# A change to a kernel

A Trainium2 kernel in Tile for eight cores. Each change is traced through the code before it is run; then its result is given, and at the end why.

## The inputs

From the reference program:

~~~python
kernel_name = 'mk_decoder_postln_d1_seqx_r8_0bb897'
~~~

The reference program's inputs, by name, type and shape, before any split over the cores:

~~~text
x: bfloat16 [8, 256, 128]
ctx_1024: bfloat16 [8, 1601, 128]
L0_attn_Wq: bfloat16 [128, 128]
L0_attn_Wk: bfloat16 [128, 128]
L0_attn_Wv: bfloat16 [128, 128]
L0_attn_Wp: bfloat16 [128, 128]
L0_attn_pos_emb_k: bfloat16 [256, 8]
L0_xattn_Wq: bfloat16 [128, 128]
L0_xattn_Wk: bfloat16 [128, 128]
L0_xattn_Wv: bfloat16 [128, 128]
L0_xattn_Wo: bfloat16 [128, 128]
L0_ffn_Wr: bfloat16 [128, 8]
L0_ffn_W1: bfloat16 [8, 128, 512]
L0_ffn_W2: bfloat16 [8, 512, 128]
~~~

## The kernel

This version passes the check below.

~~~python
from concourse import mybir
import concourse.bass as bass
from concourse.libnrt import PhysicalAddress, get_dma_mask_from_physical, logical_to_physical_core_id
BF = mybir.dt.bfloat16
F32 = mybir.dt.float32
F16 = mybir.dt.float16
U32 = mybir.dt.uint32
AF = mybir.ActivationFunctionType
OP = mybir.AluOpType
AX = mybir.AxisListType
PSUM = bass.MemoryType.PSUM
END = object()
GROUP = [list(range(8))]
C = 128
NCH = 2
NB = C // 16
NKT = 13
PREP = (1, 1, 1, 1, 1, 0, 1, 1, 1, 0, 1, 0, 0, 0, 0, 0, 1, 1, 0, 0, 2)
NEXT = (0, 0, 0, 0, 0, 0, 0, 0, 0, 0, 1, 0, 1, 0, 1, 1, 1, 1, 2, 1, 0)
EARLY = 3
SC = 1.0 / (8.0 ** 0.5)
_DBG = False
def input_shard_spec():
    s = ("core_a", "core_b", "hbm")
    return {"x": (s, None, None), "ctx_1024": (s, None, None)}
def kernel(tc, ins, outs):
    nc = tc.nc
    with tc.tile_pool(name="cp", bufs=1) as cp, tc.tile_pool(
        name="wp", bufs=2
    ) as wp, tc.tile_pool(
        name="big", bufs=3, space=PSUM
    ) as pbig, tc.tile_pool(name="ms", bufs=1, space=PSUM) as pms, tc.tile_pool(
        name="ac", bufs=1, space=PSUM
    ) as pac:
        with tc.manual_schedule(engines={mybir.EngineType.PE}):
            _body(tc, nc, ins, outs, cp, wp, pbig, pms, pac)
def _body(tc, nc, ins, outs, cp, wp, pbig, pms, pac):
    V, S, G, T = nc.vector, nc.scalar, nc.gpsimd, nc.tensor
    def dump(name, ap):
        if _DBG:
            d = nc.dram_tensor("dbg_" + name, list(ap.shape), ap.dtype)
            nc.sync.dma_start(out=d[:], in_=ap)
    def load(eng, n, src, shape):
        t = cp.tile(shape, BF, name=n)
        eng.dma_start(out=t[:], in_=src)
        return t
    x_tok = load(nc.sync, "x_tok", ins["x"][0].rearrange("(c p) d -> p c d", p=C), [C, NCH, 128])
    wq = load(nc.scalar, "wq", ins["L0_attn_Wq"][:, :], [128, 128])
    wk = load(nc.sync, "wk", ins["L0_attn_Wk"][:, :], [128, 128])
    posn = load(nc.scalar, "posn", ins["L0_attn_pos_emb_k"].rearrange("(t p) d -> p t d", p=128), [128, 2, 8])
    wv = load(nc.sync, "wv", ins["L0_attn_Wv"][:, :], [128, 128])
    ctx = cp.tile([128, NKT, 128], BF, name="ctx")
    cin = ins["ctx_1024"][0]
    nc.sync.dma_start(out=ctx[:, 0:12, :], in_=cin[0:1536, :].rearrange("(p k) d -> p k d", p=128))
    xk = load(nc.scalar, "xk", ins["L0_xattn_Wk"][:, :], [128, 128])
    nc.sync.dma_start(out=ctx[0:65, 12, :], in_=cin[1536:1601, :])
    xv = load(nc.sync, "xv", ins["L0_xattn_Wv"][:, :], [128, 128])
    wr = load(nc.sync, "wr", ins["L0_ffn_Wr"][:, :], [128, 8])
    warm = cp.tile([128, 512], BF, name="warm")
    V.memset(warm[:], 0.0)
    tab = cp.tile([1, 8], F32, name="tab")
    S.activation(tab[:], warm[0:1, 0:8], AF.Exp)
    pwm = pac.tile([128, 512], F32, name="pwm", tag="acc")
    def spin(n):
        for _ in range(n):
            T.matmul(pwm[:], warm[:, 0:128], warm[:], start=True, stop=True)
    idb = cp.tile([128, 128], BF, name="idb")
    idf = cp.tile([128, 128], F32, name="idf")
    idh = cp.tile([128, 128], F16, name="idh")
    G.memset(idf[:], 1.0)
    G.affine_select(out=idf[:], in_=idf[:], pattern=[[-1, 128]], compare_op=OP.is_equal, fill=0.0, base=0, channel_multiplier=1)
    V.tensor_copy(idb[:], idf[:])
    r4 = cp.tile([8, 4, 32], BF, name="r4")
    G.memset(r4[:], 1.0)
    G.affine_select(out=r4[:], in_=r4[:], pattern=[[-8, 4], [1, 32]], compare_op=OP.is_equal, fill=0.0, base=0, channel_multiplier=-1)
    mj = cp.tile([128, 16], F32, name="mj")
    G.memset(mj[:], SC)
    G.affine_select(out=mj[:], in_=mj[:], pattern=[[8, 16]], compare_op=OP.is_ge, fill=0.0, base=-120, channel_multiplier=1)
    G.affine_select(out=mj[:], in_=mj[:], pattern=[[-8, 16]], compare_op=OP.is_ge, fill=0.0, base=127, channel_multiplier=-1)
    m16 = cp.tile([128, 16], F32, name="m16")
    G.memset(m16[:], 1.0)
    G.affine_select(out=m16[:], in_=m16[:], pattern=[[-8, 16]], compare_op=OP.is_ge, fill=0.0, base=0, channel_multiplier=1)
    G.affine_select(out=m16[:], in_=m16[:], pattern=[[8, 16]], compare_op=OP.is_ge, fill=0.0, base=7, channel_multiplier=-1)
    mh = cp.tile([128, 8, 16], BF, name="mh")
    V.tensor_tensor(out=mh[:], in0=m16[:, 0:8].unsqueeze(2).broadcast_to([128, 8, 16]), in1=m16[:, 8:16].unsqueeze(2).broadcast_to([128, 8, 16]), op=OP.add)
    WqS = cp.tile([128, 4, 4, 8, 4], BF, name="WqS")
    xq = load(nc.gpsimd, "xq", ins["L0_xattn_Wq"][:, :], [128, 128])
    wp_ = load(nc.gpsimd, "wp_", ins["L0_attn_Wp"][:, :], [128, 128])
    xo = load(nc.gpsimd, "xo", ins["L0_xattn_Wo"][:, :], [128, 128])
    G.memset(WqS[:], 0.0)
    vs = cp.tile([128, 2, 16, 17], BF, name="vs")
    G.memset(vs[:, :, :, 16:17], 1.0)
    v2 = cp.tile([128, NKT, 16, 9], BF, name="v2")
    G.memset(v2[:, :, :, 8:9], 1.0)
    epsc = cp.tile([C, 1], F32, name="epsc")
    G.memset(epsc[:], -0.5)
    spin(4)
    xT = cp.tile([128, 256], BF, name="xT")
    px = pms.tile([128, 256], BF, name="px", tag="ms")
    for c in range(NCH):
        T.transpose(px[:, c * C:(c + 1) * C], x_tok[:, c, :], idb[:])
    V.tensor_copy(xT[:], px[:])
    pw = pbig.tile([128, 3, 128], BF, name="pw", tag="big")
    T.transpose(pw[:, 0, :], wq[:], idb[:])
    WqT = cp.tile([128, 128], BF, name="WqT")
    V.tensor_copy(WqT[:], pw[:, 0, :])
    wqR = cp.tile([128, 16, 16, 8], BF, name="wqR")
    for g in range(2):
        V.tensor_copy(wqR[:, g * 8:g * 8 + 8], WqT[:, g * 64:g * 64 + 64].rearrange("p (h d) -> p h d", d=8).unsqueeze(2).broadcast_to([128, 8, 16, 8]))
    eT = cp.tile([8, 512], BF, name="eT")
    ptx = cp.tile([128, 496], BF, name="ptx")
    kh = cp.tile([128, 256], BF, name="kh")
    kl = cp.tile([128, 256], BF, name="kl")
    WkT = cp.tile([128, 128], BF, name="WkT")
    WvT = cp.tile([128, 128], BF, name="WvT")
    V.tensor_copy(idh[:], idf[:])
    def prefix():
        T.transpose(pw[:, 1, :], wk[:], idb[:])
        S.copy(WkT[:], pw[:, 1, :])
        pet = pac.tile([8, 256], BF, name="pet", tag="acc")
        for t in range(2):
            T.transpose(pet[:, t * 128:(t + 1) * 128], posn[:, t, :], idb[:])
        for o, n, i0 in ((127, 128, 128), (255, 128, 0), (0, 127, -128), (383, 128, -127)):
            src = pet[:, i0:i0 + n] if i0 >= 0 else pet[:, -i0:1 - i0].broadcast_to([8, n])
            S.activation(eT[:, o:o + n], src, AF.Copy, scale=2.0)
        pk = pms.tile([128, 256], F32, name="pk", tag="ms")
        T.matmul(pk[:], WkT[:], xT[:], start=True, stop=True)
        S.copy(kh[:], pk[:])
        V.tensor_tensor(out=kl[:], in0=pk[:], in1=kh[:], op=OP.subtract)
        yield
        pp = pac.tile([128, 496], F32, name="pp", tag="acc")
        for k in range(4):
            for g in range(4):
                jr = 4 * g + k
                T.matmul(pp[32 * g:32 * g + 32, :], r4[:, k, :], eT[:, jr:jr + 496], start=(k == 0), stop=(k == 3), skip_group_check=True, tile_position=(0, 32 * g))
        S.copy(ptx[:], pp[:])
        yield
    def late_consts():
        negm = cp.tile([128, 1], F32, name="negm")
        V.tensor_reduce(out=negm[:], in_=idf[:, 1:128:4], axis=AX.X, op=OP.add, negate=True)
        tri = cp.tile([C, C], BF, name="tri")
        G.memset(tri[:], 1.0)
        G.affine_select(out=tri[:], in_=tri[:], pattern=[[1, C]], compare_op=OP.is_ge, fill=0.0, base=0, channel_multiplier=-1)
        ones = cp.tile([C, C], BF, name="ones")
        G.memset(ones[:], 1.0)
        iot = cp.tile([C, 8], F32, name="iot")
        G.iota(iot[:], pattern=[[1, 8]], base=0, channel_multiplier=0, allow_small_or_imprecise_dtypes=True)
        rlt = cp.tile([8, 8, 8], F32, name="rlt")
        G.memset(rlt[:], 1.0)
        G.affine_select(out=rlt[:], in_=rlt[:], pattern=[[1, 8], [-1, 8]], compare_op=OP.is_gt, fill=0.0, base=0, channel_multiplier=0)
        pid = G.partition_id()
        before = cp.tile([8, 8], F32, name="before")
        G.tensor_copy(before[:], rlt[:].rearrange("a p r -> a (p r)")[:, bass.ds(pid * 8, 8)])
        return negm, tri, ones, iot, before
    negm, tri, ones, iot, before = late_consts()
    WF = cp.tile([128, 2, 128], F32, name="WF")
    wrF = cp.tile([128, 8], F32, name="wrF")
    ctxT = cp.tile([128, NKT * 128], BF, name="ctxT")
    NK = 1536 + 65
    kS = cp.tile([128, 4, NK], BF, name="kS")
    onek = cp.tile([32, NK], BF, name="onek")
    G.memset(onek[:], 1.0)
    kT = [cp.tile([128, 1024], BF, name="kTa"), cp.tile([128, NK - 1024], BF, name="kTb")]
    XkT = cp.tile([128, 128], BF, name="XkT")
    XvT = cp.tile([128, 128], BF, name="XvT")
    XqT = cp.tile([128, 128], BF, name="XqT")
    km = cp.tile([128, 7], F32, name="km")
    w12 = []
    def prep():
        pw = pac.tile([128, 6, 128], BF, name="pw2", tag="acc")
        T.transpose(pw[:, 0, :], xk[:], idb[:])
        T.transpose(pw[:, 1, :], xv[:], idb[:])
        T.transpose(pw[:, 5, :], wv[:], idb[:])
        S.copy(XkT[:], pw[:, 0, :])
        pc = pbig.tile([128, 1024], BF, name="pc", tag="big")
        for kt in range(8):
            T.transpose(pc[:, kt * 128:kt * 128 + 128], ctx[:, kt, :], idb[:])
        S.copy(ctxT[:, 0:1024], pc[:])
        yield
        pc = pms.tile([128, NK - 1024], BF, name="pc1", tag="ms")
        for kt in range(8, NKT):
            m = 128 if kt < 12 else 65
            T.transpose(pc[:, (kt % 8) * 128:(kt % 8) * 128 + m], ctx[0:m, kt, :], idb[0:m, 0:m])
        S.copy(ctxT[:, 1024:NK], pc[:])
        S.copy(XvT[:], pw[:, 1, :])
        S.copy(WvT[:], pw[:, 5, :])
        yield
        for half in range(2):
            o, n = (0, 1024) if half == 0 else (1024, NK - 1024)
            pq = pbig.tile([128, 1024], F32, name="pq", tag="big")
            for a in range(0, n, 512):
                b = min(n, a + 512)
                T.matmul(pq[:, a:b], XkT[:], ctxT[:, o + a:o + b], start=True, stop=True)
            S.copy(kT[half][:], pq[:, 0:n])
            for c in range(4):
                for t in range(2):
                    (nc.sync if t else nc.gpsimd).dma_start(out=kS[t:128:4, c, o:o + n], in_=kT[half][32 * c:32 * c + 32, :])
            yield
        for t in range(2, 4):
            nc.sync.dma_start(out=kS[t:128:4, :, :], in_=onek[:].unsqueeze(1).broadcast_to([32, 4, NK]))
        w12.append(load(nc.sync, "w1", ins["L0_ffn_W1"].rearrange("e d f -> d e f"), [128, 8, 512]))
        w12.append(load(nc.sync, "w2", ins["L0_ffn_W2"].rearrange("e (t f) d -> f e t d", f=128), [128, 8, 4, 128]))
        pv = pms.tile([128, 2, 128], F32, name="pv", tag="ms")
        for t in range(2):
            T.matmul(pv[:, t, :], xT[:, t * 128:(t + 1) * 128], WvT[:], start=True, stop=True)
        pvr = pv[:].rearrange("p t (h d) -> p t h d", d=8)
        S.copy(vs[:, :, :, 0:8], pvr)
        V.tensor_tensor(out=vs[:, :, :, 8:16], in0=pvr, in1=vs[:, :, :, 0:8], op=OP.subtract)
        yield
        T.transpose(pw[:, 2, :], xq[:], idb[:])
        T.transpose(pw[:, 3, :], wp_[:], idb[:])
        T.transpose(pw[:, 4, :], xo[:], idb[:])
        for u in range(2):
            S.copy(WqS[:, :, :, :, u], pw[:, 2, :].rearrange("p (c r d) -> p c r d", c=4, d=8))
        S.copy(XqT[:], pw[:, 2, :])
        S.copy(WF[:], pw[:, 3:5, :])
        G.tensor_copy(wrF[:], wr[:])
        yield
        for k0 in range(0, NKT, 4):
            nk = min(4, NKT - k0)
            m = 128 if nk == 4 else 65
            pq = pbig.tile([128, 4, 128], F32, name="pqv", tag="big")
            for k in range(nk):
                T.matmul(pq[0:m, k, :], ctxT[:, (k0 + k) * 128:(k0 + k) * 128 + m], XvT[:], start=True, stop=True)
            if k0 == 4:
                for j, part in enumerate([kT[0][:, 256 * a:256 * a + 256] for a in range(4)] + [kT[1][:, 0:289], kT[1][:, 289:577], km[:, 0:6]]):
                    V.tensor_reduce(out=km[:, j:j + 1], in_=part, axis=AX.X, op=OP.max, apply_absolute_value=True)
            S.copy(v2[0:m, k0:k0 + nk, :, 0:8], pq[0:m, 0:nk, :].rearrange("p k (h d) -> p k h d", d=8))
            yield
    unsafe = [cp.tile([1, 1], mybir.dt.int32, name=f"unsafe_{i}") for i in range(NCH)]
    accs = [None] * NCH
    crossing = []
    x1 = [cp.tile([C, 128], F32, name=f"x1_{i}") for i in range(NCH)]
    qS = [cp.tile([128, 4, C], BF, name=f"qS_{i}") for i in range(NCH)]
    x2 = [cp.tile([C, 128], F32, name=f"x2_{i}") for i in range(NCH)]
    oh = cp.tile([C, NCH, 8], BF, name="oh")
    ohf = cp.tile([C, NCH, 8], F32, name="ohf")
    x22 = [cp.tile([C, 128], F32, name=f"x22_{i}") for i in range(NCH)]
    ohT = cp.tile([8, NCH, C], F32, name="ohT")
    lim = cp.tile([C, NCH], F32, name="lim")
    fo = [cp.tile([C, 128], F32, name=f"fo_{i}") for i in range(NCH)]
    call = cp.tile([8, 8, 1], F32, name="call")
    land = cp.tile([C, NCH, 8, 128], BF, name="land")
    mine = [cp.tile([C, 128], BF, name=f"mine_{i}") for i in range(NCH)]
    G.memset(land[:], 0.0)
    def layernorm(dst, src):
        st = wp.tile([C, 6], F32, name="bnst")
        mv = wp.tile([C, 2], F32, name="bnmv")
        rs = wp.tile([C, 1], F32, name="bnrs")
        V.bn_stats(out=st[:], in_=src)
        V.bn_aggr(out=mv[:], in_=st[:])
        V.tensor_scalar(out=rs[:], in0=mv[:, 1:2], scalar1=1e-5, scalar2=None, op0=OP.add)
        G.tensor_tensor(out=rs[:], in0=rs[:], in1=epsc[:], op=OP.pow)
        V.tensor_scalar(out=dst, in0=src, scalar1=mv[:, 0:1], scalar2=rs[:], op0=OP.subtract, op1=OP.mult)
    def attn_out(pa, k, res, dst, sp=0):
        rd = wp.tile([C, 16], F32, name=f"rd{k}")
        V.reciprocal(out=rd[:], in_=pa[:, :, 8 if k else 16])
        rb = rd[:].unsqueeze(2).broadcast_to([C, 16, 8])
        y = wp.tile([C, 16, 8], F32, name=f"y{k}")
        if k == 0:
            V.tensor_reduce(out=y[:], in_=pa[:, :, 0:16].rearrange("p h (u d) -> p h d u", u=2), axis=AX.X, op=OP.add)
            V.tensor_tensor(out=y[:], in0=y[:], in1=rb, op=OP.mult)
        else:
            V.tensor_tensor(out=y[:], in0=pa[:, :, 0:8], in1=rb, op=OP.mult)
        hot(2 * sp)
        yield
        pyt = pms.tile([128, C], F32, name="pyt", tag="ms")
        T.transpose(pyt[:], y[:].rearrange("p h d -> p (h d)"), idf[:])
        yT = wp.tile([128, C], F32, name=f"yT{k}")
        V.tensor_copy(yT[:], pyt[:])
        hot(sp)
        yield
        pr = pms.tile([C, 128], F32, name="pr", tag="ms")
        T.matmul(pr[:], yT[:], WF[:, k, :], start=True, stop=True)
        hot(6 * sp)
        xr = wp.tile([C, 128], F32, name=f"xr{k}")
        V.tensor_tensor(out=xr[:], in0=pr[:], in1=res, op=OP.add)
        layernorm(dst, xr[:])
    def self_chunk(i):
        cs = slice(i * C, (i + 1) * C)
        HB = NB // 2
        qb = [wp.tile([128, HB, 16, 16], F16, name=f"qb{z}") for z in range(2)]
        qm = [wp.tile([128, 2, HB, 8, 16], BF, name=f"qm{z}") for z in range(2)]
        pq = pms.tile([128, C], F32, name="pqs", tag="ms")
        T.matmul(pq[:], WqT[:], xT[:, cs], start=True, stop=True)
        qh = wp.tile([128, C], BF, name="qh")
        ql = wp.tile([128, C], BF, name="ql")
        V.tensor_scalar(out=qh[:], in0=pq[:], scalar1=SC, scalar2=None, op0=OP.mult)
        V.scalar_tensor_tensor(out=ql[:], in0=pq[:], scalar=SC, in1=qh[:], op0=OP.mult, op1=OP.subtract)
        def mask_q(z):
            for u, q in enumerate((qh, ql)):
                (G if i else V).tensor_tensor(
                    out=qm[z][:, u],
                    in0=q[:, z * 64:z * 64 + 64].rearrange("p (b j) -> p b j", j=16).unsqueeze(2).broadcast_to([128, HB, 8, 16]),
                    in1=mh[:].unsqueeze(1).broadcast_to([128, HB, 8, 16]),
                    op=OP.mult,
                )
        def mask_qb(z, h0, n, src):
            V.tensor_tensor(
                out=qb[z][:, :, h0:h0 + n, :].rearrange("p b h j -> p h b j"),
                in0=src[:, :, z * 64:z * 64 + 64].rearrange("p h (b j) -> p h b j", j=16),
                in1=mj[:].unsqueeze(1).unsqueeze(1).broadcast_to([128, n, HB, 16]),
                op=OP.mult,
            )
        mask_q(0)
        yield
        for g in range(2):
            pqb = pbig.tile([128, 8, C], F32, name="pqb", tag="big")
            for h in range(8):
                T.matmul(pqb[:, h, :], wqR[:, g * 8 + h].rearrange("p j d -> p (j d)"), xT[:, cs], start=True, stop=True)
            for z in range(2):
                mask_qb(z, g * 8, 8, pqb)
            yield
        mask_q(1)
        et = wp.tile([128, 2, 16, C], F16, name="et")
        def flip(u, e):
            pt = (pms if (i == 0 and u < 3) or crossing else pbig).tile([128, 2, 2, 2, 128], F16, name="pt", tag="ms" if (i == 0 and u < 3) or crossing else "big")
            for t in range(2):
                for b2 in range(2):
                    for hh in range(2):
                        T.transpose(pt[:, t, b2, hh, :], e[:, hh, b2, t * 128:(t + 1) * 128], idh[:])
            ev = et[:].rearrange("p t h (b j) -> p t b h j", j=16)
            for t in range(2):
                V.tensor_copy(ev[:, t, u * 2:u * 2 + 2], pt[:, t].rearrange("p b g (h j) -> p b (g h) j", j=16))
        prev = None
        for u in range(NB // 2):
            pbt = pbig.tile([128, 2, 2, 256], F32, name="pb0", tag="big")
            pb = [pbt[:, 0], pbt[:, 1]]
            for b2 in range(2):
                b = u * 2 + b2
                s0 = i * C + b * 16
                for hh in range(2):
                    T.matmul(pb[hh][:, b2, :], qb[b // HB][:, b % HB, hh * 8:hh * 8 + 8, :].rearrange("p h j -> p (h j)"), ptx[:, 240 - s0:496 - s0], start=(b2 == 0), stop=False, skip_group_check=True)
            yield
            for b2 in range(2):
                b = u * 2 + b2
                for k, (qi, kk) in enumerate(((0, kh), (1, kh), (0, kl))):
                    for hh in range(2):
                        p = slice(hh * 64, hh * 64 + 64)
                        T.matmul(pb[hh][:, b2, :], qm[b // HB][p, qi, b % HB].rearrange("p h j -> p (h j)"), kk[p, :], start=False, stop=(k == 2), skip_group_check=True)
            e = wp.tile([128, 2, 2, 256], F16, name="e")
            mx = [wp.tile([128, 2], F32, name=f"mx{hh}") for hh in range(2)]
            for hh in range(2):
                V.tensor_reduce(out=mx[hh][:], in_=pb[hh], axis=AX.X, op=OP.max, negate=True)
            for hh in range(2):
                for b2 in range(2):
                    S.activation(e[:, hh, b2, :], pb[hh][:, b2, :], AF.Exp, bias=mx[hh][:, b2:b2 + 1])
            yield
            if prev is not None:
                flip(*prev)
                yield
            prev = (u, e)
        flip(*prev)
        yield
        if crossing:
            yield
        pa = pms.tile([C, 16, 17], F32, name="pa", tag="ms")
        for h in range(16):
            for t in range(2):
                T.matmul(pa[:, h, :], et[:, t, h, :], vs[:, t, h, :], start=(t == 0 and h == 0), stop=(t == 1), skip_group_check=True)
        yield
        for _ in attn_out(pa, 0, x_tok[:, i, :], x1[i][:]):
            yield
            if crossing:
                yield
        yield
        if crossing:
            yield
        px1 = pms.tile([128, C], F32, name="px1", tag="ms")
        T.transpose(px1[:], x1[i][:], idf[0:C, 0:C])
        x1T = wp.tile([128, 2, C], BF, name="x1T")
        V.tensor_copy(x1T[:, 0], px1[:])
        V.tensor_tensor(out=x1T[:, 1], in0=px1[:], in1=x1T[:, 0], op=OP.subtract)
        yield
        if crossing:
            yield
        pqp = (pms if i else pac).tile([128, C], F32, name="pqp", tag="ms" if i else "acc")
        T.matmul(pqp[:], XqT[:], x1T[:, 0], start=True, stop=True)
        qk = wp.tile([128, 1], F32, name="qk")
        V.tensor_reduce(out=qk[:], in_=pqp[:], axis=AX.X, op=OP.max, apply_absolute_value=True)
        V.tensor_tensor(out=qk[:], in0=qk[:], in1=km[:, 6:7], op=OP.mult)
        if crossing:
            yield
            yield
        def bound():
            pb = (pms if i else pac).tile([1, 16], F32, name="pbd", tag="ms" if i else "acc")
            T.matmul(pb[:], qk[:], m16[:], start=True, stop=True)
            bm = wp.tile([1, 1], F32, name="bm")
            V.tensor_reduce(out=bm[:], in_=pb[:], axis=AX.X, op=OP.max)
            V.tensor_scalar(out=unsafe[i][:], in0=bm[:], scalar1=60.0 / SC, scalar2=None, op0=OP.is_gt)
        if i:
            bound()
            yield
        pq2 = pms.tile([128, 4, C], F32, name="pq2", tag="ms")
        for c in range(4):
            for u in range(2):
                T.matmul(pq2[:, c, :], WqS[:, c].rearrange("p r d t -> p (r d t)"), x1T[:, u], start=(u == 0), stop=(u == 1))
            if c == 2 and i == 0:
                bound()
        q2h = wp.tile([128, 4, C], BF, name="q2h")
        V.tensor_copy(q2h[:], pq2[:])
        V.scalar_tensor_tensor(out=qS[i][:], in0=q2h[:], scalar=negm[:], in1=pq2[:], op0=OP.mult, op1=OP.add)
        yield
    def guard(i):
        val = nc.values_load(unsafe[i][0:1, 0:1], engines=(mybir.EngineType.PE, mybir.EngineType.DVE), min_val=0, max_val=1)
        with tc.If(val > 0, preferred_fallthrough_block=False):
            mxs = wp.tile([C, 16, 4], F32, name="mxs")
            for c in range(4):
                for r in range(4):
                    for j in range(4):
                        n = min(512, NK - 512 * j)
                        p = pms.tile([C, 512], F32, name="pmx", tag="ms")
                        T.matmul(p[:, 0:n], qS[i][32 * r:32 * r + 32, c, :], kS[32 * r:32 * r + 32, c, 512 * j:512 * j + n], start=True, stop=True)
                        V.tensor_reduce(out=mxs[:, 4 * c + r, j:j + 1], in_=p[:, 0:n], axis=AX.X, op=OP.max)
            Mx = wp.tile([C, 16, 32], F32, name="Mx")
            V.memset(Mx[:], 0.0)
            V.tensor_reduce(out=Mx[:, :, 2], in_=mxs[:], axis=AX.X, op=OP.max, negate=True)
            pm = pms.tile([128, 4, C], F32, name="pmt", tag="ms")
            for c in range(4):
                T.transpose(pm[:, c, :], Mx[:, 4 * c:4 * c + 4, :].rearrange("p r i -> p (r i)"), idf[:])
            V.tensor_tensor(out=qS[i][:], in0=qS[i][:], in1=pm[:], op=OP.add)
    def cross():
        def av(i, kt, es):
            if kt == 0:
                accs[i] = pac.tile([C, 16, 9], F32, name="pa2", tag="acc")
            pa = accs[i]
            m = 128 if kt < 12 else 65
            for r in range(4):
                for c in range(4):
                    h = 4 * c + r
                    T.matmul(pa[:, h, :], es[r // 2][0:m, r % 2, c, :], v2[0:m, kt, h, :], start=(kt == 0 and r == 0 and c == 0), stop=(kt == NKT - 1), skip_group_check=True)
        prev = None
        for i in range(NCH):
            guard(i)
            for kt in range(NKT):
                m = 128 if kt < 12 else 65
                pbs = [pbig.tile([128, 2, 4, C], F32, name="pbx", tag="big") for _ in range(2)]
                for c in range(4):
                    for r in range(4):
                        T.matmul(pbs[r // 2][0:m, r % 2, c, :], kS[32 * r:32 * r + 32, c, kt * 128:kt * 128 + m], qS[i][32 * r:32 * r + 32, c, :],
                                 start=True, stop=True, skip_group_check=True)
                es = []
                for rp in range(2):
                    e = wp.tile([128, 2, 4, C], BF, name="ex", bufs=5)
                    S.activation(e[0:m], pbs[rp][0:m], AF.Exp, scale=SC)
                    es.append(e)
                yield
                if prev is not None:
                    av(*prev)
                    if prev[1] == NKT - 1:
                        yield prev[0]
                prev = (i, kt, es)
                yield
        av(*prev)
    def post_chunk(i, sp=0):
        yield from attn_out(accs[i], 1, x1[i][:], x2[i][:], sp)
        dump(f"x2_{i}", x2[i][:])
        yield
        px2 = pms.tile([128, C], F32, name="px2", tag="ms")
        T.transpose(px2[:], x2[i][:], idf[:])
        x2T = wp.tile([128, C], F32, name="x2T")
        x2b = wp.tile([128, C], BF, name="x2b")
        V.tensor_copy(x2b[:], px2[:])
        V.tensor_copy(x2T[:], px2[:])
        G.tensor_scalar(out=x22[i][:], in0=x2[i][:], scalar1=2.0, scalar2=None, op0=OP.mult)
        hot(sp)
        yield
        pl = pms.tile([C, 8], F32, name="pl", tag="ms")
        T.matmul(pl[:], x2T[:], wrF[:], start=True, stop=True)
        m8 = wp.tile([C, 8], F32, name="m8")
        ix = wp.tile([C, 8], U32, name="ix")
        V.max(out=m8[:], in_=pl[:])
        V.max_index(out=ix[:], in_max=m8[:], in_values=pl[:])
        ixf = wp.tile([C, 1], F32, name="ixf")
        V.tensor_copy(ixf[:], ix[:, 0:1])
        V.tensor_scalar(out=oh[:, i], in0=iot[:], scalar1=ixf[:], scalar2=None, op0=OP.is_equal)
        nm = wp.tile([C, 1], F32, name="nm")
        V.tensor_scalar(out=nm[:], in0=m8[:, 0:1], scalar1=-1.0, scalar2=None, op0=OP.mult)
        ee = wp.tile([C, 8], F32, name="ee")
        S.activation(ee[:], pl[:], AF.Exp, bias=nm[:])
        sm = wp.tile([C, 1], F32, name="sm")
        V.tensor_reduce(out=sm[:], in_=ee[:], axis=AX.X, op=OP.add)
        V.reciprocal(out=sm[:], in_=sm[:])
        V.tensor_copy(ohf[:, i], oh[:, i])
        ohp = wp.tile([C, 8], F32, name="ohp")
        V.tensor_scalar(out=ohp[:], in0=oh[:, i], scalar1=sm[:], scalar2=None, op0=OP.mult)
        yield
        yield x2b, ohp
    def positions(i):
        ppp = pms.tile([C, 8], F32, name="ppp", tag="ms")
        T.matmul(ppp[:], tri[:], oh[:, i], start=True, stop=(i == 0))
        for j in range(i):
            T.matmul(ppp[:], ones[:], oh[:, j], start=False, stop=(j == i - 1))
        ps = wp.tile([C, 8], F32, name="ps")
        V.tensor_tensor(out=ps[:], in0=ppp[:], in1=ohf[:, i], op=OP.mult)
        V.tensor_reduce(out=lim[:, i:i + 1], in_=ps[:], axis=AX.X, op=OP.add)
        V.tensor_scalar(out=lim[:, i:i + 1], in0=lim[:, i:i + 1], scalar1=-1.0, scalar2=320.5, op0=OP.mult, op1=OP.add)
        poT = (pms if i == 0 else pbig).tile([8, C], F32, name="poT", tag="ms" if i == 0 else "big")
        T.transpose(poT[:], ohf[:, i], idf[:])
        V.tensor_copy(ohT[:, i], poT[:])
    def ffn1(ph, e, x2b):
        for f in range(4):
            T.matmul(ph[:, f, :], w12[0][:, e, f * 128:(f + 1) * 128], x2b[:], start=True, stop=True)
    def ffn2(po, e, hs):
        for f in range(4):
            T.matmul(po[:], hs[:, f, :], w12[1][:, e, f, :], start=(f == 0), stop=(f == 3))
    def relu(eng, hs, ph):
        if eng is S:
            S.activation(hs[:], ph[:], AF.Relu)
        else:
            V.tensor_scalar(out=hs[:], in0=ph[:], scalar1=0.0, scalar2=None, op0=OP.max)
    def axpy(dst, po, scalar, add, minus=False):
        V.scalar_tensor_tensor(out=dst, in0=po, scalar=scalar, in1=add, op0=OP.mult, op1=OP.subtract if minus else OP.add)
    late = []
    def early_post(i):
        for r in post_chunk(i):
            if r is None:
                yield
                yield
        x2b, ohp = r
        late.append(r)
        yield
        positions(i)
        yield
        for e in range(EARLY):
            ph = pms.tile([128, 4, C], F32, name="ph", tag="ms")
            ffn1(ph, e, x2b)
            hs = wp.tile([128, 4, C], BF, name="hs")
            relu(V, hs, ph)
            yield
            yield
            po = pms.tile([C, 128], F32, name="po", tag="ms")
            ffn2(po, e, hs)
            axpy(fo[i][:], po[:], ohp[:, e:e + 1], fo[i][:] if e else x2[i][:], e == 0)
            yield
            yield
    def filler(i):
        x2b, ohp = late[0]
        q = []
        def f2():
            e, hs = q.pop(0)
            po = pbig.tile([C, 128], F32, name="pof", tag="big")
            ffn2(po, e, hs)
            tmp = wp.tile([C, 128], F32, name="tmp")
            S.activation(tmp[:], po[:], AF.Copy, scale=ohp[:, e:e + 1])
            G.tensor_tensor(out=fo[i][:], in0=fo[i][:], in1=tmp[:], op=OP.add)
        for e in range(EARLY, 8):
            ph = pbig.tile([128, 4, C], F32, name="phf", tag="big")
            ffn1(ph, e, x2b)
            hs = wp.tile([128, 4, C], BF, name="hsf", bufs=4)
            relu(S, hs, ph)
            q.append((e, hs))
            yield
            if len(q) == 3:
                f2()
                yield
        while q:
            f2()
            yield
    fill = []
    def hot(n):
        for _ in range(n):
            next(fill[0], None)
    def chain(*gens):
        for g in gens:
            yield from g
    def drain(g):
        for _ in g:
            pass
    side = chain(prefix(), prep())
    selfs = chain(*[self_chunk(i) for i in range(1, NCH)])
    for n, _ in enumerate(self_chunk(0)):
        for g, plan in ((side, PREP), (selfs, NEXT)):
            for _ in range(plan[n] if n < len(plan) else 0):
                next(g, None)
    drain(side)
    crossing.append(True)
    others = [selfs]
    for tag in cross():
        if tag is not None:
            others.append(early_post(tag))
        for g in others:
            next(g, None)
    for g in others:
        drain(g)
    out = outs[0]
    psp = nc.sync.partition_id()
    with tc.collective(replica_groups=GROUP, shared_outs=[call[:], land[:]], sems=1 + NCH) as cc:
        keep = [None, None]
        def counts():
            pcn = pac.tile([8, 1], F32, name="pcn", tag="acc")
            for i in range(NCH):
                T.matmul(pcn[:], oh[:, i], ones[:, 0:1], start=(i == 0), stop=(i == NCH - 1))
            cnt = cp.tile([8, 1], F32, name="cnt")
            V.tensor_copy(cnt[:], pcn[:])
            inc = cc.remote_dma_broadcast_einops(call[:], cnt[:], remote_sem=cc.sems[0], repeat="R p f -> S p R f")
            cc.wait_inc(cc.sems[0], inc, acquire=[call[:]])
            cm = cp.tile([8, 8], F32, name="cm")
            V.tensor_tensor(out=cm[:], in0=call[:].rearrange("p r f -> p (r f)"), in1=before[:], op=OP.mult)
            base = cp.tile([8, 1], F32, name="base")
            V.tensor_reduce(out=base[:], in_=cm[:], axis=AX.X, op=OP.add)
            return base
        def kept(base):
            pbs = pbig.tile([C, NCH], F32, name="pbs", tag="big")
            for i in range(NCH):
                T.matmul(pbs[:, i:i + 1], ohT[:, i], base[:], start=True, stop=True)
            kp = cp.tile([C, NCH], F32, name="kp")
            V.tensor_tensor(out=kp[:], in0=pbs[:], in1=lim[:], op=OP.is_lt)
            return kp
        def finish(i):
            layernorm(mine[i][:], fo[i][:])
            for arm in tc.SwitchCoreId([mybir.EngineType.Pool]):
                rank = arm.logical % 8
                node0 = arm.logical - rank
                dst = [logical_to_physical_core_id(node0 + r) for r in range(8)]
                if rank == 0:
                    total = 0
                    for r in range(1, 8):
                        total += bin(get_dma_mask_from_physical(dst[r], dst[0])).count("1")
                    cc.wait_inc(cc.sems[1 + i], total, acquire=[land[:, i]])
                else:
                    pa = PhysicalAddress.from_phys(dst[0], node_id=arm.node_id_4)
                    cc.remote_dma(land[:, i, rank, :], mine[i][:], remote_sem=cc.sems[1 + i], pid=pa.pnc, routing_id=pa.rid,
                                  dma_engine_mask=get_dma_mask_from_physical(arm.pa.phys, dst[0]))
            with tc.If(psp == 0):
                nc.sync.dma_start(out=out[0, i * C:(i + 1) * C, :], in_=mine[i][:])
                nc.sync.dma_start(out=out[1:8, i * C:(i + 1) * C, :].rearrange("r p d -> p r d"), in_=land[:, i, 1:8, :])
        last = NCH - 1
        fill.append(filler(0))
        for r in post_chunk(last, True):
            pass
        drain(fill[0])
        x2b, ohp = r
        q = []
        base = None
        def f2():
            e, hs = q.pop(0)
            po = (pbig if e > 5 else pac if e % 2 else pms).tile([C, 128], F32, name="pot", tag="big" if e > 5 else "acc" if e % 2 else "ms")
            ffn2(po, e, hs)
            axpy(fo[last][:], po[:], ohp[:, e:e + 1], fo[last][:] if e else x2[last][:], e == 0)
        for e in range(10):
            if e < 8:
                ph = pbig.tile([128, 4, C], F32, name="pht", tag="big")
                ffn1(ph, e, x2b)
                hs = wp.tile([128, 4, C], BF, name="hst", bufs=4)
                relu(S, hs, ph)
                q.append((e, hs))
            if e > 1:
                f2()
            if e == 1:
                base = counts()
            if e == 3:
                positions(last)
            if e == 8:
                kp = kept(base)
                axpy(fo[0][:], fo[0][:], kp[:, 0:1], x22[0][:])
                finish(0)
        axpy(fo[last][:], fo[last][:], kp[:, last:NCH], x22[last][:])
        finish(last)
~~~

## The check

Each version is built for the chip and then run in the instruction-level simulator with its race detector on. The run must end, and the outputs must be finite and agree with the reference within bounds. A version can fail by a data race, a semaphore race, a deadlock, NaN or inf, wrong values, a read of memory that it has not written, or a refusal by the build. The simulator fills memory that was never written with NaN and refuses most reads of bytes that still belong to an earlier tile. Tile gives a tile its slot at its first write; tiles of one tag take their slots in the order in which the code first writes them, while other ready work may be reordered; a deadlock over slots is found when the kernel is built. The race detector takes semaphore waits and drains, with what follows from them, as order. Queue order serves between TensorE's matmuls and transposes, except in the row-tile case below; on another engine it does not order a compute instruction's write after an earlier compute instruction's read, whatever the distance. It also counts as data races, when nothing orders them, two engines on one PSUM bank and 32-partition quadrant, reads included; two matmuls from different row tiles of one tiling mode into one bank and quadrant; and two Pool instructions in which different Q7 cores both read or both write the same 16 partitions, the cores being counted from each operand's start partition. A wait on an engine's compute instruction covers its earlier compute instructions. Most reads of SBUF or PSUM bytes last written under another tensor's name are refused, padding included.

## Change 1, to the kernel above

~~~diff
--- before.py
+++ after.py
@@ -1,3 +1,4 @@
+import struct
 from concourse import mybir
 import concourse.bass as bass
 from concourse.libnrt import PhysicalAddress, get_dma_mask_from_physical, logical_to_physical_core_id
@@ -15,10 +16,11 @@
 NCH = 2
 NB = C // 16
 NKT = 13
-PREP = (1, 1, 1, 1, 1, 0, 1, 1, 1, 0, 1, 0, 0, 0, 0, 0, 1, 1, 0, 0, 2)
-NEXT = (0, 0, 0, 0, 0, 0, 0, 0, 0, 0, 1, 0, 1, 0, 1, 1, 1, 1, 2, 1, 0)
+PREP = (1, 0, 1, 1, 0, 1, 1, 0, 0, 1, 0, 0, 1, 0, 1, 0, 1, 0, 0, 0, 2)
+NEXT = (0, 0, 0, 0, 0, 0, 1, 0, 0, 1, 0, 1, 0, 0, 1, 1, 1, 1, 2, 1, 0)
 EARLY = 3
 SC = 1.0 / (8.0 ** 0.5)
+BOUND_BITS = struct.unpack("<i", struct.pack("<f", 60.0 / SC))[0]
 _DBG = False
 def input_shard_spec():
     s = ("core_a", "core_b", "hbm")
@@ -107,6 +109,12 @@
     wqR = cp.tile([128, 16, 16, 8], BF, name="wqR")
     for g in range(2):
         V.tensor_copy(wqR[:, g * 8:g * 8 + 8], WqT[:, g * 64:g * 64 + 64].rearrange("p (h d) -> p h d", d=8).unsqueeze(2).broadcast_to([128, 8, 16, 8]))
+    mj1 = cp.tile([128, 16], F16, name="mj1")
+    spin(1)
+    pqs = pms.tile([128, 256], F32, name="pqs", tag="ms")
+    T.matmul(pqs[:], WqT[:], xT[:], start=True, stop=True)
+    qh = cp.tile([128, 256], BF, name="qh")
+    ql = cp.tile([128, 256], BF, name="ql")
     eT = cp.tile([8, 512], BF, name="eT")
     ptx = cp.tile([128, 496], BF, name="ptx")
     kh = cp.tile([128, 256], BF, name="kh")
@@ -123,17 +131,13 @@
         for o, n, i0 in ((127, 128, 128), (255, 128, 0), (0, 127, -128), (383, 128, -127)):
             src = pet[:, i0:i0 + n] if i0 >= 0 else pet[:, -i0:1 - i0].broadcast_to([8, n])
             S.activation(eT[:, o:o + n], src, AF.Copy, scale=2.0)
+        etd = nc.dram_tensor("etd", [8, 512], BF)
+        nc.scalar.dma_start(out=etd[:, 0:511], in_=eT[:, 0:511])
+        nc.scalar.dma_start(out=ptx[:], in_=bass.AP(etd, 0, [[1, 16], [512, 8], [1, 496]]))
         pk = pms.tile([128, 256], F32, name="pk", tag="ms")
         T.matmul(pk[:], WkT[:], xT[:], start=True, stop=True)
         S.copy(kh[:], pk[:])
         V.tensor_tensor(out=kl[:], in0=pk[:], in1=kh[:], op=OP.subtract)
-        yield
-        pp = pac.tile([128, 496], F32, name="pp", tag="acc")
-        for k in range(4):
-            for g in range(4):
-                jr = 4 * g + k
-                T.matmul(pp[32 * g:32 * g + 32, :], r4[:, k, :], eT[:, jr:jr + 496], start=(k == 0), stop=(k == 3), skip_group_check=True, tile_position=(0, 32 * g))
-        S.copy(ptx[:], pp[:])
         yield
     def late_consts():
         negm = cp.tile([128, 1], F32, name="negm")
@@ -200,7 +204,7 @@
             nc.sync.dma_start(out=kS[t:128:4, :, :], in_=onek[:].unsqueeze(1).broadcast_to([32, 4, NK]))
         w12.append(load(nc.sync, "w1", ins["L0_ffn_W1"].rearrange("e d f -> d e f"), [128, 8, 512]))
         w12.append(load(nc.sync, "w2", ins["L0_ffn_W2"].rearrange("e (t f) d -> f e t d", f=128), [128, 8, 4, 128]))
-        pv = pms.tile([128, 2, 128], F32, name="pv", tag="ms")
+        pv = pbig.tile([128, 2, 128], F32, name="pv", tag="big")
         for t in range(2):
             T.matmul(pv[:, t, :], xT[:, t * 128:(t + 1) * 128], WvT[:], start=True, stop=True)
         pvr = pv[:].rearrange("p t (h d) -> p t h d", d=8)
@@ -227,7 +231,7 @@
                     V.tensor_reduce(out=km[:, j:j + 1], in_=part, axis=AX.X, op=OP.max, apply_absolute_value=True)
             S.copy(v2[0:m, k0:k0 + nk, :, 0:8], pq[0:m, 0:nk, :].rearrange("p k (h d) -> p k h d", d=8))
             yield
-    unsafe = [cp.tile([1, 1], mybir.dt.int32, name=f"unsafe_{i}") for i in range(NCH)]
+    unsafe = [cp.tile([1, 1], F32, name=f"unsafe_{i}") for i in range(NCH)]
     accs = [None] * NCH
     crossing = []
     x1 = [cp.tile([C, 128], F32, name=f"x1_{i}") for i in range(NCH)]
@@ -281,25 +285,22 @@
         HB = NB // 2
         qb = [wp.tile([128, HB, 16, 16], F16, name=f"qb{z}") for z in range(2)]
         qm = [wp.tile([128, 2, HB, 8, 16], BF, name=f"qm{z}") for z in range(2)]
-        pq = pms.tile([128, C], F32, name="pqs", tag="ms")
-        T.matmul(pq[:], WqT[:], xT[:, cs], start=True, stop=True)
-        qh = wp.tile([128, C], BF, name="qh")
-        ql = wp.tile([128, C], BF, name="ql")
-        V.tensor_scalar(out=qh[:], in0=pq[:], scalar1=SC, scalar2=None, op0=OP.mult)
-        V.scalar_tensor_tensor(out=ql[:], in0=pq[:], scalar=SC, in1=qh[:], op0=OP.mult, op1=OP.subtract)
+        if i == 0:
+            V.tensor_scalar(out=qh[:], in0=pqs[:], scalar1=SC, scalar2=None, op0=OP.mult)
+            V.scalar_tensor_tensor(out=ql[:], in0=pqs[:], scalar=SC, in1=qh[:], op0=OP.mult, op1=OP.subtract)
         def mask_q(z):
             for u, q in enumerate((qh, ql)):
                 (G if i else V).tensor_tensor(
                     out=qm[z][:, u],
-                    in0=q[:, z * 64:z * 64 + 64].rearrange("p (b j) -> p b j", j=16).unsqueeze(2).broadcast_to([128, HB, 8, 16]),
+                    in0=q[:, i * C + z * 64:i * C + z * 64 + 64].rearrange("p (b j) -> p b j", j=16).unsqueeze(2).broadcast_to([128, HB, 8, 16]),
                     in1=mh[:].unsqueeze(1).broadcast_to([128, HB, 8, 16]),
                     op=OP.mult,
                 )
         def mask_qb(z, h0, n, src):
-            V.tensor_tensor(
+            (G if i else V).tensor_tensor(
                 out=qb[z][:, :, h0:h0 + n, :].rearrange("p b h j -> p h b j"),
                 in0=src[:, :, z * 64:z * 64 + 64].rearrange("p h (b j) -> p h b j", j=16),
-                in1=mj[:].unsqueeze(1).unsqueeze(1).broadcast_to([128, n, HB, 16]),
+                in1=(mj1 if i else mj)[:].unsqueeze(1).unsqueeze(1).broadcast_to([128, n, HB, 16]),
                 op=OP.mult,
             )
         mask_q(0)
@@ -308,10 +309,16 @@
             pqb = pbig.tile([128, 8, C], F32, name="pqb", tag="big")
             for h in range(8):
                 T.matmul(pqb[:, h, :], wqR[:, g * 8 + h].rearrange("p j d -> p (j d)"), xT[:, cs], start=True, stop=True)
+            if i:
+                qbs = wp.tile([128, 8, C], F16, name="qbs")
+                S.activation(qbs[:], pqb[:], AF.Copy, scale=SC)
+                pqb = qbs
             for z in range(2):
                 mask_qb(z, g * 8, 8, pqb)
             yield
         mask_q(1)
+        if i == 0:
+            V.tensor_scalar(out=mj1[:], in0=mj[:], scalar1=0.0, scalar2=None, op0=OP.is_gt)
         et = wp.tile([128, 2, 16, C], F16, name="et")
         def flip(u, e):
             pt = (pms if (i == 0 and u < 3) or crossing else pbig).tile([128, 2, 2, 2, 128], F16, name="pt", tag="ms" if (i == 0 and u < 3) or crossing else "big")
@@ -326,18 +333,22 @@
         for u in range(NB // 2):
             pbt = pbig.tile([128, 2, 2, 256], F32, name="pb0", tag="big")
             pb = [pbt[:, 0], pbt[:, 1]]
-            for b2 in range(2):
-                b = u * 2 + b2
-                s0 = i * C + b * 16
-                for hh in range(2):
-                    T.matmul(pb[hh][:, b2, :], qb[b // HB][:, b % HB, hh * 8:hh * 8 + 8, :].rearrange("p h j -> p (h j)"), ptx[:, 240 - s0:496 - s0], start=(b2 == 0), stop=False, skip_group_check=True)
-            yield
-            for b2 in range(2):
-                b = u * 2 + b2
-                for k, (qi, kk) in enumerate(((0, kh), (1, kh), (0, kl))):
+            def content():
+                for b2 in range(2):
+                    b = u * 2 + b2
+                    for k, (qi, kk) in enumerate(((0, kh), (1, kh), (0, kl))):
+                        for hh in range(2):
+                            p = slice(hh * 64, hh * 64 + 64)
+                            T.matmul(pb[hh][:, b2, :], qm[b // HB][p, qi, b % HB].rearrange("p h j -> p (h j)"), kk[p, :], start=(u == 0 and b2 == 0 and k == 0), stop=(u > 0 and k == 2), skip_group_check=True)
+            def pos():
+                for b2 in range(2):
+                    b = u * 2 + b2
+                    s0 = i * C + b * 16
                     for hh in range(2):
-                        p = slice(hh * 64, hh * 64 + 64)
-                        T.matmul(pb[hh][:, b2, :], qm[b // HB][p, qi, b % HB].rearrange("p h j -> p (h j)"), kk[p, :], start=False, stop=(k == 2), skip_group_check=True)
+                        T.matmul(pb[hh][:, b2, :], qb[b // HB][:, b % HB, hh * 8:hh * 8 + 8, :].rearrange("p h j -> p (h j)"), ptx[:, 240 - s0:496 - s0], start=(u > 0 and b2 == 0), stop=(u == 0), skip_group_check=True)
+            (pos if u else content)()
+            yield
+            (content if u else pos)()
             e = wp.tile([128, 2, 2, 256], F16, name="e")
             mx = [wp.tile([128, 2], F32, name=f"mx{hh}") for hh in range(2)]
             for hh in range(2):
@@ -385,9 +396,7 @@
         def bound():
             pb = (pms if i else pac).tile([1, 16], F32, name="pbd", tag="ms" if i else "acc")
             T.matmul(pb[:], qk[:], m16[:], start=True, stop=True)
-            bm = wp.tile([1, 1], F32, name="bm")
-            V.tensor_reduce(out=bm[:], in_=pb[:], axis=AX.X, op=OP.max)
-            V.tensor_scalar(out=unsafe[i][:], in0=bm[:], scalar1=60.0 / SC, scalar2=None, op0=OP.is_gt)
+            V.tensor_reduce(out=unsafe[i][:], in_=pb[:], axis=AX.X, op=OP.max)
         if i:
             bound()
             yield
@@ -402,8 +411,8 @@
         V.scalar_tensor_tensor(out=qS[i][:], in0=q2h[:], scalar=negm[:], in1=pq2[:], op0=OP.mult, op1=OP.add)
         yield
     def guard(i):
-        val = nc.values_load(unsafe[i][0:1, 0:1], engines=(mybir.EngineType.PE, mybir.EngineType.DVE), min_val=0, max_val=1)
-        with tc.If(val > 0, preferred_fallthrough_block=False):
+        val = nc.values_load(unsafe[i][0:1, 0:1].bitcast(mybir.dt.int32), engines=(mybir.EngineType.PE, mybir.EngineType.DVE), min_val=0, max_val=0x7FFFFFFF)
+        with tc.If(val > BOUND_BITS, preferred_fallthrough_block=False):
             mxs = wp.tile([C, 16, 4], F32, name="mxs")
             for c in range(4):
                 for r in range(4):
~~~

### Trace

1. Hunks in order.
 - `struct` import, `BOUND_BITS`, new `PREP` and `NEXT`.
 - Setup: `mj1`, `spin(1)`, and one `pqs` [128,256] under tag `ms`. `qh`/`ql` become 256-wide tiles of `cp`.
 - `prefix`: the sixteen `r4` matmuls and one yield go. `eT` goes to DRAM `etd` and comes back into `ptx` through a hand-built pattern.
 - `pv` moves from `ms` to `big`.
 - `unsafe` becomes F32.
 - `self_chunk`: `qh`/`ql` are formed once. For chunk 1, `mask_qb` runs on Pool from the new SBUF tile `qbs` with `mj1`.
 - Scores: `content()` comes before `pos()` when u=0, with new start/stop flags.
 - `bound` writes its maximum directly. `guard` compares float bits.

2. The `ptx` layout. The old `r4[a,k,m]` is one where m = 8k+a, so row 32g+8k+a held `eT[a, jr:jr+496]` with jr = 4g+k, that is, row 8·jr+a. The new `[[1, 16], [512, 8], [1, 496]]` gives row 8j+d the elements 512d+j … 512d+j+495. First: j=0, d=0 reads 0..495. Middle: j=7, d=3 reads 1543..2038, which is row 3, columns 7..502. Last: j=15, d=7 reads columns 15..510. `etd[:, 0:511]` writes columns 0..510 of each row, and `eT` covers 0..510 through starts 0, 127, 255 and 383. Column 511 is neither written nor read. The values match: the old matmul by ones copied bf16 exactly.

3. Is the read of `etd` ordered after its write? Both DMAs are on `nc.scalar`, and the Trainium skill says a shared queue does not order a DMA's read after an earlier DMA's write; the completion semaphore does. So the order must come from Tile's dependency tracking between the two accesses of `etd`. Both name the same tensor handle. The printed lines add no wait by hand and do not show whether a DRAM tensor outside a pool is tracked. This stays the main risk, as does acceptance of a [16,8,496] source for a [128,496] destination; the element counts agree (63488). The destination keeps its partitions in dim 0.

4. `pqs` in `ms` (one slot). Order: `px`, read into `xT`; then `pqs`, whose matmul needs `xT` anyway; then its readers `qh` and `ql` in chunk 0's first segment; then `pk` when `PREP[0]` runs `prefix`. Both readers precede `pk` in the code, so the slot comes free. `spin(1)` rewrites `pwm` before `pet` takes `acc`. `pet` is read into `eT` before `pw2`. No cycle there.

5. Side plan. The side has 1 + 10 yields: `prefix`, `pc`, `pc1`, two halves, `pv`, `xq`, four `v2` groups. The new `PREP` runs them at n = 0, 2, 3, 5, 6, 9, 12, 14, 16, and two at 20: eleven, and `drain(side)` finishes. Chunk 0 yields: 0 mask, 1–2 pqb, 3–4 u0, 5–7 u1, 8–10 u2, 11–13 u3, 14 last flip, 15 `pa`, 16–18 output, 19 `px1`, 20 `pq2`. First use against write: `kh`/`kl`, n=3 against 0; `ptx`, n=4 against 0; `vs`, n=15 against 9; `WF`, n=17 to 18 against 12; `XqT`, `WqS` and `km`, n=20 against 12, 12 and 16. All are written first. `pqp` takes `acc` at n=20, after `pw2`'s last reads at n=12.

6. Chunk 1 plan. `NEXT` steps at n = 6, 9, 11, 14, 15, 16, 17, twice at 18, and 19: ten steps: mask, g0, g1, u0 mid/end, u1 mid/end, flip0, u2 mid/end. Does it take `e` slots (two) that chunk 0 still holds? Chunk 0's last `flip` is in segment n=14; chunk 1's first `e` is at n=15. That closes it. `et` has one slot per chunk. `qh`/`ql` columns 128..255 are written at i==0, before n=6. `mj1` is written after n=2 and read at n=9.

7. `big` has three slots. Only `pbt` lives across a yield. At n=5, `pbt` u1 and then `pq`; at n=9, u2 is finished, then `pv`, then `pqb`; at n=11, `pbt` u3 and then chunk 1's `pqb`, drained by `S.activation` in the same step; at n=18, the flip and then `pbt` u2. In the crossing, one `pbt` with two `pbs` makes three, and the `pbs` are read in their own segment. During n=15→16 `pa` holds `ms`, while chunk 1's flips use `big` because `crossing` is empty. `ms` is safe.

8. Crossing: the rest of chunk 1 takes about 19 steps, and cross gives 26 before `guard(1)`. `pa` is written and read in consecutive side steps, and `early_post` joins only afterwards. `unsafe[1]` and `qS[1]` exist in time.

9. Score flags. u=0: `content` sets start at b2=0, k=0 once for each hh; `pb[hh]` is 2·256·4 = 2048 bytes, one bank. b2=1, k=0 finds cleared bits on columns 256..511 and overwrites. k=1, 2 add, then `pos` adds with stop. u=1 and u=3: `pos` starts at b2=0 and overwrites at b2=1; `content` adds and stops at k=2. The row tiles hh=0 and hh=1 of `content` write different banks, so no pair from different row tiles of one tiling mode meets in one bank. The closures are called inside their own iteration, so `u`, `pb` are current.

10. Chunk 1's Pool masks: `pqb` is rebound to `qbs` (F16, SBUF) before `mask_qb`, so Pool reads no PSUM. Its rounding: fp32·SC to F16, then times 1.0, the same as one rounding before. `mj1 = mj > 0` is exactly 0 or 1. All operands start at partition 0, so each Q7 core keeps its own partitions. New space: `qbs` 2 × 2 KiB, `mj1` 32 B, `qh`/`ql` unchanged in total; small.

11. Guard: the bound is a maximum of non-negative products, and non-negative float bits sort like integers, so `val > BOUND_BITS` equals the old `is_gt`. The range 0..0x7FFFFFFF covers it. `bitcast` keeps the tensor and its four bytes. The Trainium skill does not say how a register compare treats so large a constant; it fits 31 bits.

12. Weighing: layout, flags, slots and first writes all close. The riskiest new access is the read of `etd` after its write on one DMA queue, whose order rests on both DMAs naming `etd`, so that Tile supplies the wait. If that failed, a DRAM data race would come first; next, a build refusal of the shapes. The forecast is that the version should pass.

Verdict before the run: it passes the check (chance of passing: 77 in 100).

### Result

The version passed the check.

## Why change 1 passed

A near version deadlocked:

~~~text
concourse.bass_interp.DeadlockException: Deadlock detected!
Tile pet_255 (needed by I-256, InstMatmult from kernel.py::129) is waiting for a slot of tag 'acc' of pool 'ac' (bufs=1); all of that tag's slots are held by pwm_134.
If the tiles on a line above must be live at the same time, raise bufs= for their tag or give some of them another tag.
Core 0, ins I-257, InstMatmult from kernel.py::129 deadlocked waiting for instruction I-256, InstMatmult from kernel.py::129 to start in instruction I-257
Core 0, ins I-258, InstActivation from kernel.py::132 deadlocked waiting for instruction I-256, InstMatmult from kernel.py::129 to complete in instruction I-258
[cut]
~~~

From that version to this one:

~~~diff
--- before.py
+++ after.py
@@ -111,4 +111,5 @@
         V.tensor_copy(wqR[:, g * 8:g * 8 + 8], WqT[:, g * 64:g * 64 + 64].rearrange("p (h d) -> p h d", d=8).unsqueeze(2).broadcast_to([128, 8, 16, 8]))
     mj1 = cp.tile([128, 16], F16, name="mj1")
+    spin(1)
     pqs = pms.tile([128, 256], F32, name="pqs", tag="ms")
     T.matmul(pqs[:], WqT[:], xT[:], start=True, stop=True)
@@ -134,5 +135,4 @@
         nc.scalar.dma_start(out=etd[:, 0:511], in_=eT[:, 0:511])
         nc.scalar.dma_start(out=ptx[:], in_=bass.AP(etd, 0, [[1, 16], [512, 8], [1, 496]]))
-        spin(1)
         pk = pms.tile([128, 256], F32, name="pk", tag="ms")
         T.matmul(pk[:], WkT[:], xT[:], start=True, stop=True)
~~~

The narrowest point is the single `acc` slot: `pac` has `bufs=1`, and `pwm` and `pet` both carry `tag="acc"`. `spin(1)` writes `pwm` once more. It sits just before `pqs`, in code that runs ahead of `prefix`. So all writes of `pwm` precede the first write of `pet`, the transposes of `posn`. `pwm` can be released, and `pet` takes the slot.

The near version differs only in where that line stands: inside `prefix`, after the `etd` DMAs and so after the `pet` transposes. There `pwm` has an accessor later than `pet`'s first write. PE runs under `tc.manual_schedule`, so the late matmul stays behind the transposes. They wait for a slot that is not released until that matmul is done. The message names this: `pet_255`, needed by I-256, waits for tag `acc`, "held by pwm_134". I-257 waits for I-256 to start, and I-258 for it to complete. The message does not print the late spin's id, but no other line differs.

The rule that a tile keeps its slot until every accessor has run is Tile's; the one slot comes from the code, the holder from the message. The other new hazard, `ptx` read from `etd` after its write, rests on both DMAs naming `etd`, and ran clean under the race detector.

On a chip. No chip run of this version is shown, and a pass in the simulator leaves that open.

The trace in hindsight. Step 4 decided it: "`spin(1)` rewrites `pwm` before `pet` takes `acc`". Step 12 counted the slots among what closes and ranked `etd` as the riskiest access.

Step 7 is false in "Only `pbt` lives across a yield": `pw`, also tag `big`, is written in setup and used again by `prefix` after chunk 0's first yield. It is done before the first `pqb`. Step 11 is false in "a maximum of non-negative products": through `m16` each value is a sum of eight products, still non-negative, so the bit order stands.

Step 3 rested on builder behaviour that the printed lines do not show. The pass settles that the two `etd` accesses were ordered and that the source shape was accepted. For step 11 it shows the build took the large constant; whether the guarded block ran is not printed.

To carry over. When a warm-up matmul on an old PSUM tile is added or moved, check that it comes before the first write of the next tile of that tag where the tag has one slot and PE order is manual.
